# A change to a kernel

A Trainium2 kernel in raw Bass. Each change is traced through the code before it is run; then its result is given, and at the end why.

## The inputs

From the reference program:

~~~python
kernel_name = 'mk_lm_tower_d1_tok_ids1024_r4_8096b7'
~~~

The reference program's inputs, by name, type and shape:

~~~text
x: int32 [32, 128]
L0_tok_emb_W: float32 [256, 64]
L0_tok_emb_b: float32 [256]
L0_tok_Wq: float32 [256, 256]
L0_tok_bq: float32 [256]
L0_tok_Wk: float32 [256, 256]
L0_tok_bk: float32 [256]
L0_tok_Wv: float32 [256, 256]
L0_tok_bv: float32 [256]
L0_tok_Wo: float32 [256, 256]
L0_tok_bo: float32 [256]
L0_attn_Wq: float32 [256, 256]
L0_attn_Wk: float32 [256, 256]
L0_attn_Wv: float32 [256, 256]
L0_attn_Wbeta: float32 [256, 16]
L0_attn_Wg: float32 [256, 256]
L0_attn_Wout: float32 [256, 256]
L0_attn_ln_g: float32 [256]
L0_attn_ln_b: float32 [256]
L0_ffn_gate_w: float32 [32, 256]
L0_ffn_gate_b: float32 [32]
L0_ffn_w1: float32 [32, 257, 1024]
L0_ffn_w2: float32 [32, 1025, 256]
~~~

## The kernel

This version passes the check below. Parts that the changes do not touch are left out, as marked.

~~~python
import concourse.bass as bass
from concourse import mybir
from contextlib import ExitStack
F32 = mybir.dt.float32
I32 = mybir.dt.int32
ALU = mybir.AluOpType
ACT = mybir.ActivationFunctionType
AX = mybir.AxisListType
P = 128
B, T = 32, 128
E, C = 256, 64
H, D = 16, 16
X, HID, TOPK = 32, 1024, 8
KT = E // P
PAIRS = B // 2
HP = H // 2
GB = P // H
QB = P // X
QUADS = B // QB
NPROJ = 4 * E + H
HT = HID // P
EPS = 1e-5
BIG = 1e30
START = 16
class Chain:
    def __init__(self, eng, sem):
        self.eng, self.sem, self.base, self.k, self.i, self.per, self.first = eng, sem, 0, 0, None, 0, 0
# ... lines 28 to 31 left out
    def link(self, ins):
        self.k += 1
        ins.then_inc(self.sem, 1)
        self.eng.wait_ge(self.sem, self.value())
    def enter(self, i, per, first=0):
        self.base, self.k, self.i, self.per, self.first = self.base + self.k, 0, i, per, first
# ... lines 38 to 40 left out
def tower(nc, a, out):
    with ExitStack() as life:
        sems = {}
        fresh = []
        def sem(name):
            assert name not in sems, name
            sems[name] = life.enter_context(nc.semaphore(name))
            if "chain" not in name:
                fresh.append(sems[name])
            return sems[name]
        def sb(ctx, name, shape, dt=F32, side=None):
            return ctx.enter_context(nc.sbuf_tensor(name, shape, dt, **({"side": side} if side else {})))
        def pb(ctx, name, width):
            return ctx.enter_context(nc.psum_tensor(name, [P, width], F32))
# ... lines 55 to 59 left out
        m["rec_out"] = nc.dram_tensor("rec_out", [B, E, T], F32, kind="Internal").ap()
# ... lines 61 to 63 left out
        for name, shape in (("w_out", [P, KT, E]), ("ln_gb", [P, 2, KT]), ("gb", [P, 1])):
            m[name] = sb(life, name, shape)
        tables = life.enter_context(ExitStack())
        m["h_tab"] = sb(tables, "h_tab", [P, PAIRS, E], side="right")
        m["g_tab"] = sb(tables, "g_tab", [P, PAIRS, E], side="right")
        m["onehot"] = sb(tables, "onehot", [P, PAIRS, T], side="right")
        m["ao"] = [sb(tables, f"ao{i}", [P, QB, KT, T], side="right") for i in range(2)]
# ... lines 71 to 80 stand in the diff
            recurrence(nc, a, m, sem, lambda n, s, d=F32: sb(mid, n, s, d), lambda n, w: pb(mid, n, w))
        held.close()
        for name, shape in (("h2", [P, B, E]), ("picked", [P, QUADS, T]), ("merged", [P, KT, X, B]),
                            ("b1_sb", [X, HID]), ("b2_sb", [X, E])):
            m[name] = sb(life, name, shape)
        weights = life.enter_context(ExitStack())
        m["w1_sb"] = [sb(weights, "w1_sb0", [P, QB, KT, HID])]
# ... lines 88 to 106 left out
def inverse_root(nc, ch, x, y, t):
    ch.link(nc.vector.tensor_scalar(t.bitcast(I32), x.bitcast(I32), 1, None, ALU.logical_shift_right))
    ch.link(nc.vector.tensor_scalar(y.bitcast(I32), t.bitcast(I32), -1.0, float(0x5F3759DF), ALU.mult, ALU.add))
    for _ in range(3):
        ch.link(nc.vector.scalar_tensor_tensor(t, y, -0.5, y, ALU.mult, ALU.mult))
        ch.link(nc.vector.tensor_tensor(t, t, x, ALU.mult))
        ch.link(nc.vector.scalar_tensor_tensor(y, t, 1.5, y, ALU.add, ALU.mult))
def bcast_rows(vec, parts=P):
    return vec.partition_broadcast(parts)
def token_attention(nc, a, m, sem, sb):
# ... lines 117 to 119 left out
    w_nat = sb("w_nat", [P, 4, KT, E])
    w_t = sb("w_t", [P, 4, KT, E])
    bqk = sb("bqk", [P, 2, KT])
    bv_b, bo_b = sb("bv_b", [P, E]), sb("bo_b", [P, E])
    tok = sb("tok", [P, PAIRS, T], I32)
    cid = sb("cid", [P, 1])
    col_head = sb("col_head", [P, GB])
    row_half = sb("row_half", [P, 2])
    ident64 = sb("ident64", [P, C])
    cnt, stats6, same_half = m["cnt"], m["stats6"], m["same_half"]
    cnt1, absent = sb("cnt1", [P, PAIRS]), sb("absent", [P, PAIRS])
    log_diag = sb("log_diag", [P, PAIRS, C])
    logc = sb("logc", [P, PAIRS, C])
    emb_t = sb("emb_t", [P, KT, P])
    q_t = sb("q_t", [P, KT, P])
    k_t = sb("k_t", [P, KT, C])
    k_heads = sb("k_heads", [P, KT, GB, C])
    v_tab = sb("v_tab", [P, E])
    v_pair = sb("v_pair", [P, HP, 2, D])
    base = sb("base", [P, E])
    score = sb("score", [P, H, C])
# ... lines 141 to 179 stand in the diff
            pch.link(nc.gpsimd.memset(ident[:], 0.0))
            pch.link(nc.gpsimd.affine_select(out=ident[:], in_=ident[:], compare_op=ALU.not_equal, fill=1.0,
                                             base=0, pattern=[[-1, P]], channel_multiplier=1))
            for s in range(2):
                pch.link(nc.gpsimd.iota(cid[s * C:(s + 1) * C], pattern=[[0, 1]], base=0, channel_multiplier=1,
                                        allow_small_or_imprecise_dtypes=True))
            pch.link(nc.gpsimd.memset(m["mhalf"][:], -0.5))
            for s in range(2):
                pch.link(nc.gpsimd.memset(row_half[s * C:(s + 1) * C, s:s + 1], 1.0))
                pch.link(nc.gpsimd.memset(row_half[s * C:(s + 1) * C, 1 - s:2 - s], 0.0))
            pch.link(nc.gpsimd.memset(col_head[:], 1.0))
            pch.link(nc.gpsimd.affine_select(out=col_head[:], in_=col_head[:], compare_op=ALU.is_ge, fill=0.0,
# ... lines 192 to 208 stand in the diff
                                                   None, ALU.add)
            last.then_inc(emb_ok, 1)
            dve.wait_ge(masks, START + 1)
            dve.wait_ge(ld_x, START + 32)
            ch.link(nc.vector.tensor_scalar(onehot[:], tok[:], cid[:, 0:1], None, ALU.is_equal))
# ... lines 214 to 219 stand in the diff
                                               float(D) ** -0.5, ALU.add, ALU.mult)
            last.then_inc(q_ok, 1)
            for k in range(KT):
# ... lines 223 to 235 stand in the diff
            nc.vector.tensor_tensor(v_pair[:], v_tab[:].rearrange("p (g s d) -> p g s d", s=2, d=D),
                                    half.unsqueeze(3).broadcast_to([P, HP, 2, D]), ALU.mult)
# ... lines 238 to 253 stand in the diff
                                     start=ki == 0, stop=ki == KT - 1)
            for ko in range(KT):
                for ki in range(KT):
                    last = nc.tensor.matmul(ps[4][:, 2 * P + ko * C:2 * P + (ko + 1) * C],
# ... lines 258 to 278 stand in the diff
        logit = [sbx(f"logit{i}", [P, H, C]) for i in range(2)]
        prob = [sbx(f"prob{i}", [P, H * C]) for i in range(2)]
        prob_t = [sbx(f"prob_t{i}", [P, HP, P]) for i in range(2)]
        half = [sbx(f"half{i}", [P, H, C // 2]) for i in range(2)]
        quarter = [sbx(f"quarter{i}", [P, H, C // 4]) for i in range(2)]
        den = [sbx(f"den_h{i}", [P, H]) for i in range(2)]
        rden = [sbx(f"rden_h{i}", [P, H]) for i in range(2)]
# ... lines 286 to 295 left out
        def par(name):
            return [sem(f"{name}{i}") for i in range(2)]
        sc_ok, lg_ok, ex_ok, hf_ok, dn_ok, rd_ok, rr_ok, rs_mm, rs_ok = (
# ... lines 299 to 301 left out
        TURNS = PAIRS // 2
# ... lines 303 to 305 left out
        def turns(work, enter=None):
# ... lines 307 to 311 left out
        def run(eng, work, enter=None, leave=None):
            prefix = turns(work)
            next(prefix)
            with eng.Fori(2, TURNS) as t:
                if enter:
                    enter(t)
                for s in range(2):
                    work(*pairs(t, s, range(4)))
            if leave:
# ... lines 321 to 329 stand in the diff
                pool.wait_ge(ex_ok[s], START + i)
                nc.gpsimd.tensor_tensor(logit[s][:], score[:],
                                        logc[:, bass.ds(2 * i + s, 1)].broadcast_to([P, H, C]), ALU.add)\
                    .then_inc(sc_ok[s], 1)
            def partial_sums(i, s):
                p = prob[s][:].rearrange("p (h c) -> p h c", c=C)
                pool.wait_ge(ex_ok[s], START + i + 1)
                pool.wait_ge(rd_ok[s], START + i)
                nc.gpsimd.tensor_tensor(half[s][:], p[:, :, 0:C // 2], p[:, :, C // 2:], ALU.add).then_inc(hf_ok[s], 1)
# ... lines 339 to 348 left out
        def _(dve):
            ch = Chain(dve, sem("v_chain1"))
            def softmax_input(i, s):
# ... lines 352 to 354 left out
                nc.vector.tensor_tensor(logit[s][:], logit[s][:], top.unsqueeze(2).broadcast_to([P, H, C]),
                                        ALU.subtract).then_inc(lg_ok[s], 1)
            def denominators(i, s):
# ... lines 358 to 360 left out
                nc.vector.reciprocal(rden[s][:], den[s][:]).then_inc(rd_ok[s], 1)
            def normalise(i, s):
# ... lines 363 to 365 left out
                nc.vector.tensor_tensor(cx_t[s][:].rearrange("p k c -> p (k c)"), ps_c[s][:, 0:E],
                                        r_sp[s][:].rearrange("p k c -> p (k c)"), ALU.mult).then_inc(cx_ok[s], 1)
            def output(i, s):
                dve.wait_ge(y_mm[s], START + i + 1)
                dve.wait_ge(h_ok[s], START + i)
                nc.vector.tensor_tensor(yrow[s][:], ps_y[s][:, 0:E], base[:], ALU.add).then_inc(y_ok[s], 1)
# ... lines 372 to 385 left out
        def _(act):
            def exponential(i, s):
# ... lines 388 to 390 left out
                nc.scalar.activation(prob[s][:], logit[s][:].rearrange("p h c -> p (h c)"),
                                     ACT.Exp).then_inc(ex_ok[s], 1)
            def copy_prob(i, s):
                act.wait_ge(pt_mm[s], START + i + 1)
                act.wait_ge(cx_mm[s], START + i)
                nc.scalar.copy(prob_t[s][:].rearrange("p g c -> p (g c)"), ps_t[:]).then_inc(pt_ok[s], 1)
            def repeat_inverse(i, s):
                act.wait_ge(rd_ok[s], START + i + 1)
                act.wait_ge(rs_mm[s], START + i)
                nc.scalar.copy(r_rep[s][:], rden[s][:].unsqueeze(2).broadcast_to([P, H, D])).then_inc(rr_ok[s], 1)
            def copy_spread(i, s):
                act.wait_ge(rs_mm[s], START + i + 1)
                act.wait_ge(cx_ok[s], START + i)
                nc.scalar.copy(r_sp[s][:].rearrange("p k c -> p (k c)"), ps_c[s][:, E:2 * E]).then_inc(rs_ok[s], 1)
            def keep_row(i, s):
# ... lines 406 to 415 stand in the diff
                    repeat_inverse(*p1)
                if p3:
                    keep_row(*p3)
            run(nc.scalar, work)
        @block.tensor
        def _(pe):
# ... lines 422 to 435 left out
            def spread(i, s):
                pe.wait_ge(rr_ok[s], START + i + 1)
                pe.wait_ge(rs_ok[s], START + i)
                for k in range(KT):
                    last = nc.tensor.transpose(ps_c[s][:, E + k * P:E + (k + 1) * P],
                                               r_rep[s][:, k * GB:(k + 1) * GB].rearrange("p h d -> p (h d)"), ident[:])
                last.then_inc(rs_mm[s], 1)
# ... lines 443 to 447 left out
                                            start=k == 0, stop=k == KT - 1)
                last.then_inc(y_mm[s], 1)
            def work(p0, p1, p2, p3):
                if p1:
# ... lines 452 to 461 stand in the diff
TV = 2 * PAIRS
HB = E // KT // D
IB = 4
UT = 2 * IB * T
# ... lines 466 to 472 stand in the diff
    ex2 = sb("ex2", [P, PAIRS])
    mean_row, var_row = sb("mean_row", [P, PAIRS]), sb("var_row", [P, PAIRS])
    mean_b = sb("mean_b", [P, PAIRS])
# ... lines 476 to 490 stand in the diff
        ps_qk = [ctx.enter_context(nc.psum_tensor(f"ps_qk{i}", [P, 2 * E], F32)) for i in range(2)]
        ps_vg = [ctx.enter_context(nc.psum_tensor(f"ps_vg{i}", [P, 2 * E], F32)) for i in range(2)]
# ... lines 493 to 508 stand in the diff
            mean_r, var_r = mean_row[:], var_row[:]
            nc.vector.tensor_scalar(wn[:], cnt[:], 1.0 / T, None, ALU.mult)
            ch.link(row_statistics(nc, ch, stats6[:], mean_r, var_r, dm[:], 0.0))
            nc.vector.tensor_tensor(wm[:, 0], wn[:], mean_r, ALU.mult).then_inc(w_ok, 1)
            dve.wait_ge(sum_mm, START + 1)
            ch.link(nc.vector.tensor_tensor(dm[:], mean_r, ps[0][:, 0:PAIRS], ALU.subtract))
            ch.link(nc.vector.tensor_tensor(ex2[:], dm[:], dm[:], ALU.mult))
            ch.link(nc.vector.tensor_tensor(ex2[:], ex2[:], var_r, ALU.add))
            nc.vector.tensor_tensor(wm[:, 1], wn[:], ex2[:], ALU.mult).then_inc(w_ok, 1)
            nc.vector.tensor_copy(mean_b[:], ps[0][:, 0:PAIRS])
            dve.wait_ge(sum_mm, START + 2)
# ... lines 520 to 523 left out
            nc.vector.scalar_tensor_tensor(shift_b[:], mean_b[:], -1.0, rstd[:, 0], ALU.mult, ALU.mult)\
                .then_inc(sh_ok, 1)
            def rows(i, s):
                r = 2 * i + s
                dve.wait_ge(xt_mm[s], START + i)
                nc.vector.tensor_scalar(x1[s][:].unsqueeze(1), h_tab[:, bass.ds(r, 1)], mean_row[:, bass.ds(r, 1)],
                                        rstd[:, 1, bass.ds(r, 1)], ALU.subtract, ALU.mult).then_inc(x_ok[s], 1)
            def values(i, s):
                r = 2 * i + s
# ... lines 533 to 569 stand in the diff
                step(i, ahead=False)
        @block.scalar
        def _(act):
            def copy_rows(i, s):
                act.wait_ge(xt_mm[s], START + i + 1)
                act.wait_ge(vg_mm[s], START + i)
                nc.scalar.copy(x1_t[s][:].rearrange("p k c -> p (k c)"), ps_x[s][:, 0:E]).then_inc(xt_ok[s], 1)
            def activations(i, s):
# ... lines 578 to 589 stand in the diff
                h = h_tab[:, bass.ds(r, 1)].rearrange("p o e -> p (o e)")
                nc.scalar.activation(h, h, ACT.Identity, bias=shift_b[:, bass.ds(r, 1)], scale=rstd[:, 0, bass.ds(r, 1)])
            def step(i, ahead=True):
                for s in range(2):
# ... lines 594 to 598 left out
            act.wait_ge(sh_ok, START + 1)
# ... lines 600 to 605 left out
        def _(pe):
            for n in range(2):
                pe.wait_ge(w_ok, START + n + 1)
                nc.tensor.matmul(ps[n][:, 0:PAIRS], same_half[:], wm[:, n], start=True, stop=True).then_inc(sum_mm, 1)
            pe.wait_ge(ld_a, START + 16 * 5)
            def transpose_rows(i, s):
                pe.wait_ge(x_ok[s], START + i + 1)
                pe.wait_ge(xt_ok[s], START + i)
                for k in range(KT):
                    last = nc.tensor.transpose(ps_x[s][:, k * P:(k + 1) * P], x1[s][:, k * P:(k + 1) * P], ident[:])
                last.then_inc(xt_mm[s], 1)
            def project(i, s):
                pe.wait_ge(xt_ok[s], START + i + 1)
                pe.wait_ge(raw_ok[s], START + i)
# ... lines 620 to 622 left out
                last.then_inc(qk_mm[s], 1)
                pe.wait_ge(bt_ok[s], START + i)
                pe.wait_ge(vg_free[s], START + i)
# ... lines 626 to 629 left out
                last.then_inc(vg_mm[s], 1)
# ... lines 631 to 633 left out
                    if ahead:
                        transpose_rows(i + 1, s)
            for s in range(2):
                transpose_rows(0, s)
# ... lines 638 to 643 stand in the diff
            i, n = i + 1, n - 2 * UN
        while n < 0:
            i, n = i - 1, n + 2 * UN
        self.i, self.n = i, n
        self.u = 2 * UN * i + n
        self.pair, self.s = 2 * i + n // UN, n // UN
        self.v = 4 * i + n // 4
        self.k, self.block = n // 4 % 2, n % 4
        self.first = n % UN == 0
def recurrence(nc, a, m, sem, sb, pb):
    ident, onehot, tab, sel, rec_out = m["ident"], m["onehot"], m["tab"], m["sel"], m["rec_out"]
# ... lines 655 to 667 left out
    TURNS = PAIRS // 2
    with ExitStack() as ctx:
        block = ctx.enter_context(nc.Block())
        (k_ok, st_ok, q_mm, q_ok, x_mm, u_mm, a_ok, t_dve, t_pool, t_act, sc_ok, rd_ok, sm_ok, oe_ok) = (
            sem(n) for n in ("rk_ok", "rst_ok", "rq_mm", "rq_ok", "rx_mm", "ru_mm", "ra_ok", "rt_dve", "rt_pool",
                             "rt_act", "rsc_ok", "rrd_ok", "rsm_ok", "roe_ok"))
# ... lines 674 to 700 left out
        def _(pool):
            def readout(i, n):
# ... lines 703 to 705 left out
                if x.first:
                    pool.wait_ge(q_ok, START + x.pair + 1)
                nc.gpsimd.tensor_tensor(read[n % 2][:], state[n % 4][:].rearrange("p (b i t) -> p b i t", b=2, i=IB),
                                        q_pos[x.s][:, :, x.k].unsqueeze(2).broadcast_to([P, 2, IB, T]), ALU.mult)\
                    .then_inc(rd_ok, 1)
            def late_updates(i, n):
# ... lines 712 to 715 left out
                nc.gpsimd.tensor_tensor(out, feat, k_feat.rearrange("p (h j) -> p h j", j=D).unsqueeze(1)
                                        .broadcast_to([P, D // 2, HB, D]), ALU.mult).then_inc(t_pool, 1)
# ... lines 718 to 727 left out
        def _(act):
            def statics(i, n):
# ... lines 730 to 732 left out
                act.wait_ge(q_mm, START + x.pair - 1)
                nc.scalar.copy(hot[x.s][:].unsqueeze(1), onehot[:, bass.ds(x.pair, 1)])
                nc.scalar.copy(q_st[x.s][:].unsqueeze(1), tab[:, bass.ds(x.pair, 1), 0]).then_inc(st_ok, 1)
            def queries(i, n):
                x = Unit(i, n)
                act.wait_ge(q_mm, START + x.pair + 1)
                act.wait_ge(rd_ok, START + x.u - UN)
                nc.scalar.copy(q_pos[x.s][:], ps_x[:].rearrange("p (b w) -> p b w", b=2)[:, :, 0:KT * T]
                               .rearrange("p b (k t) -> p b k t", k=KT)).then_inc(q_ok, 1)
            def factors(i, n):
                x = Unit(i, n)
                act.wait_ge(x_mm, START + x.u + 1)
                act.wait_ge(sc_ok, START + x.u - 1)
                nc.scalar.activation(fac[n % 2][:].rearrange("p (n t) -> p n t", t=T)[:, :, 1:],
                                     ps_x[:].rearrange("p (n t) -> p n t", t=T)[:, :, 1:],
                                     ACT.Copy, bias=1.0, scale=-1.0).then_inc(a_ok, 1)
            def outputs(i, n):
                x = Unit(i, n)
                act.wait_ge(sm_ok, START + 4 * x.v + 4)
                if not (isinstance(x.v, int) and x.v < 2):
                    act.wait_ge(o_st[x.k], START + 64 * x.pair)
                nc.scalar.copy(osb[x.k][:], ps_o[:, x.k * 256:(x.k + 1) * 256].rearrange("p (b t) -> p b t", b=2))\
                    .then_inc(oe_ok, 1)
            def mirror(i, n):
# ... lines 757 to 759 left out
                nc.scalar.copy(rows[:, D // 2:, :, 0:D // 2],
                               rows[:, 0:D // 2, :, D // 2:].rearrange("p j h i -> p i h j")).then_inc(t_act, 1)
            def turn(i, first=False, last=False):
                for n in range(2 * UN):
                    if n % UN == 1 and not (last and n > UN):
                        statics(i, n - 1 + UN)
                    if not (last and n == 2 * UN - 1):
                        if n % UN == UN - 1:
                            queries(i, n + 1)
                        factors(i, n + 1)
                    if n % 4 == 1 and not (first and n == 1):
                        outputs(i, n - 5)
# ... lines 772 to 779 stand in the diff
                turn(i)
            turn(TURNS - 1, last=True)
            outputs(TURNS - 1, 2 * UN - 4)
        @block.vector
        def _(dve):
            ch = Chain(dve, sem("v_chain4"))
            def tables(i, n, piece):
                x = Unit(i, n)
                which, half = ((0, 0), (1, 0), (0, 1))[piece]
                dve.wait_ge(k_ok, START + x.pair + 1)
# ... lines 790 to 796 left out
            def scan(i, n):
                x = Unit(i, n)
                dve.wait_ge(a_ok, START + x.u + 1)
                dve.wait_ge(u_mm, START + x.u + 1)
                dve.wait_ge(rd_ok, START + x.u - 3)
                nc.vector.tensor_tensor_scan(state[n % 4][:], fac[n % 2][:], ps_u[n % 2][:], 0.0, ALU.mult, ALU.add)\
                    .then_inc(sc_ok, 1)
            def turn(i, last=False):
                for n in range(2 * UN):
                    scan(i, n)
                    if n % 4 < 3 and not (last and n >= 2 * UN - 4):
# ... lines 808 to 815 stand in the diff
        @block.tensor
        def _(pe):
            def keys(i, n):
                x = Unit(i, n)
                pe.wait_ge(t_dve, START + 3 * x.v)
                nc.tensor.matmul(ps_k[:], ident[:],
                                 tab[:, bass.ds(x.pair, 1), 1].rearrange("p o c -> p (o c)"),
                                 start=True, stop=True).then_inc(k_ok, 1)
            def expand(dst, col, stationary, pos):
                last = None
                for b in range(2):
                    rows = slice(b * C, (b + 1) * C)
# ... lines 828 to 837 stand in the diff
            def updates(i, n):
                x = Unit(i, n)
                if x.block == 0:
                    pe.wait_ge(t_dve, START + 3 * x.v + 2)
                if x.block == 2:
                    pe.wait_ge(t_pool, START + x.v + 1)
                pe.wait_ge(sc_ok, START + x.u - 1)
# ... lines 845 to 859 stand in the diff
                last.then_inc(x_mm, 1)
            def sums(i, n):
                x = Unit(i, n)
                pe.wait_ge(rd_ok, START + x.u + 1)
# ... lines 864 to 870 left out
            def turn(i, first=False, last=False):
                for n in range(2 * UN):
                    if not (last and n == 2 * UN - 1):
                        if n % UN == UN - 1:
                            queries(i, n + 1)
# ... lines 876 to 891 stand in the diff
            turn(TURNS - 1, last=True)
            for n in range(2 * UN - 2, 2 * UN):
                sums(TURNS - 1, n)
def table_views(m, dst, x, which, half):
    rows = slice(half * D // 2, (half + 1) * D // 2)
    feat = m["tab"][:, bass.ds(x.pair, 1), 2 + which, x.k * P:(x.k + 1) * P].rearrange("p o (h i) -> p i (o h)", i=D)
    return (dst[x.k][:, rows].rearrange("p i (h j) -> p i h j", j=D),
            feat[:, rows].unsqueeze(3).broadcast_to([P, D // 2, HB, D]))
def load_output_constants(eng, a, m, done):
# ... lines 901 to 905 left out
    for j in range(QB):
        eng.dma_start(m["gb"][j * X:(j + 1) * X], a["L0_ffn_gate_b"].unsqueeze(1)).then_inc(done, 16)
# ... lines 908 to 910 left out
def recurrent_outputs(nc, a, m, sem, sb, replace_tables):
# ... lines 912 to 934 left out
    with ExitStack() as ctx:
# ... lines 936 to 949 left out
        pch, ch = Chain(nc.gpsimd, sem("p_chain1")), Chain(nc.vector, sem("v_chain5"))
# ... lines 951 to 953 left out
        def sync_program(sp, tail):
# ... lines 955 to 962 left out
            for k in range(KT):
                sp.wait_ge(o_st[k], START + 64 * PAIRS)
# ... lines 965 to 977 left out
        def gpsimd_program(pool, tail):
            def first_root(q):
# ... lines 980 to 982 left out
                nc.gpsimd.tensor_tensor(shift[:], neg[:], rs[:, 0], ALU.mult).then_inc(o_pow, 1)
# ... lines 984 to 992 left out
        def scalar_program(act, tail):
            def copy_picks(q):
                act.wait_ge(o_pt, START + q + 1)
                nc.scalar.copy(pm_t[:], ps_m[:, 0:P]).then_inc(o_ptok, 1)
            def copy_sums(q):
                act.wait_ge(o_mm, START + q + 1)
                nc.scalar.copy(msb[:], ps_m[:, 0:E]).then_inc(o_mmc, 1)
# ... lines 1000 to 1048 left out
            if not tail:
                nc.scalar.preload_act_table(ACT.Exp)
                act.wait_ge(o_gwt, START + 1)
                nc.scalar.copy(gw_t[:], ps_l[:, 0:KT * X].rearrange("p (k x) -> p k x", k=KT)).then_inc(o_gwt_ok, 1)
                act.wait_ge(o_w, START + 16 * 8)
            each_step(tail, work)
        def vector_program(dve, tail):
# ... lines 1056 to 1062 left out
            def input_statistics(q):
# ... lines 1064 to 1067 left out
                nc.vector.tensor_scalar(ve[:, 0], mv[:, 0, :, 1], EPS, None, ALU.add).then_inc(o_bn, 1)
            def h2_statistics(q):
                dve.wait_ge(o_hc, START + q + 1)
                statistics(h2[:, QB * q:QB * (q + 1)], 1)
                nc.vector.tensor_scalar(ve[:, 1], mv[:, 1, :, 1], EPS, None, ALU.add).then_inc(o_bn2, 1)
# ... lines 1073 to 1079 left out
            def gate(q):
# ... lines 1081 to 1083 left out
                nc.vector.tensor_tensor(y, y, ps_h[:], ALU.mult).then_inc(o_y, 1)
            def softmax_input(q):
                dve.wait_ge(o_lg, START + q + 1)
                ch.link(nc.vector.tensor_scalar(lg[:], ps_l[:, 0:T], gb[:, 0:1], None, ALU.add))
                nc.vector.tensor_reduce(nmx[:], lg[:], AX.X, ALU.max, negate=True).then_inc(o_nm, 1)
            def pick(q):
# ... lines 1090 to 1096 left out
                nc.vector.scalar_tensor_tensor(picked[:, q], rep[:], 0.0, pr[:], ALU.is_lt, ALU.mult).then_inc(o_pm, 1)
# ... lines 1098 to 1233 left out
def load_w1(eng, a, x, h, dst, done):
    eng.dma_start(dst[:, :, h],
                  a["L0_ffn_w1"][bass.ds(x, QB), 0:E].rearrange("x (p k) n -> k p x n", k=KT)[h]).then_inc(done[h], 16)
# ... lines 1237 to 1241 left out
def experts(nc, a, m, sem, sb):
# ... lines 1243 to 1245 left out
    sel = [sb(f"sel{s}", [X, QB, B]) for s in range(2)]
# ... lines 1247 to 1249 left out
    with ExitStack() as ctx:
# ... lines 1251 to 1257 left out
        TURNS = X // QB // 2
        @block.scalar
        def _(act):
            def operands(i, s):
# ... lines 1262 to 1264 left out
                nc.scalar.copy(sel[s][:], ident[0:X, bass.ds(QB * q, QB)].unsqueeze(2)
                               .broadcast_to([X, QB, B])).then_inc(mq_ok, 1)
# ... lines 1267 to 1279 left out
        def _(sp):
            m["start"](sp)
            def store(q):
                sp.wait_ge(eo_ok, START + q + 1)
                sp.dma_start(exp_out[:, bass.ds(QB * q, QB)].rearrange("b x e -> x b e"),
                             eo[:, bass.ds(q, 1)].rearrange("p i e -> p (i e)")).then_inc(eo_st, 16)
# ... lines 1286 to 1307 left out
        def _(dve):
            with nc.vector.Fori(0, TURNS) as i:
                for s in range(2):
# ... lines 1311 to 1316 left out
                    nc.vector.tensor_copy(eo[:, bass.ds(2 * i + s, 1)], ps_2[s][:, 0:E].unsqueeze(1)).then_inc(eo_ok, 1)
# ... lines 1318 to 1369 left out
def combine(nc, m, sem, out):
    h2, picked, exp_out = m["h2"], m["picked"], m["exp_out"]
    with ExitStack() as ctx:
        def sbx(n, s):
            return ctx.enter_context(nc.sbuf_tensor(n, s, F32))
# ... lines 1375 to 1380 left out
        def par(name):
            return [sem(f"{name}{i}") for i in range(2)]
        f_mm, f_add, f_out = (par(n) for n in ("z_mm", "z_add", "z_out"))
        f_ld = sem("z_ld")
        TURNS = QUADS // 2
# ... lines 1386 to 1444 left out
~~~

## The check

Each version is built for the chip and then run in the instruction-level simulator with its race detector on. The run must end, and the outputs must be finite and agree with the reference within bounds. A version can fail by a data race, a semaphore race, a deadlock, NaN or inf, wrong values, a read of memory that it has not written, or a refusal by the build. The simulator fills memory that was never written with NaN and refuses most reads of bytes that still belong to an earlier tile.

## Change 1, to the kernel above

~~~diff
--- before.py
+++ after.py
@@ -71,10 +71,14 @@
         m["sel"] = sb(tables, "sel", [P, 4, 32], side="right")
         for name, shape in (("cnt", [P, PAIRS]), ("stats6", [P, PAIRS, 6]), ("same_half", [P, P]), ("gw", [X, E])):
             m[name] = sb(tables, name, shape, side="right")
+        held = life.enter_context(ExitStack())
+        m["w_all"] = sb(held, "w_all", [P, KT, NPROJ])
         with ExitStack() as front:
             token_attention(nc, a, m, sem, lambda n, s, d=F32: sb(front, n, s, d))
-        held = life.enter_context(ExitStack())
         m["tab"] = sb(held, "tab", [P, PAIRS, 4, E])
+        for name, shape in (("newton", [P, 4 * H]), ("norm2", [P, 2, 2 * H]), ("rnorm", [P, 2, 2 * H]),
+                            ("sq", [P, 2, 2 * H, D]), ("beta", [P, PAIRS, H])):
+            m[name] = sb(held, name, shape)
         with ExitStack() as front:
             recurrent_inputs(nc, a, m, sem, lambda n, s, d=F32: sb(front, n, s, d))
         with ExitStack() as mid:
@@ -141,39 +145,51 @@
     with ExitStack() as ctx:
         ps = [ctx.enter_context(nc.psum_tensor(f"s_ps{i}", [P, 512], F32)) for i in range(8)]
         block = ctx.enter_context(nc.Block())
-        ld_w, ld_e, ld_x = sem("ld_w"), sem("ld_e"), sem("ld_x")
-        iota_done, masks, mset = sem("iota_done"), sem("masks"), sem("mset")
-        w_tp, w_cp = sem("w_tp"), sem("w_cp")
+        ld_w = [sem(f"ld_w{n}") for n in range(4)]
+        ld_e, ld_bq, ld_bv, ld_x = (sem(n) for n in ("ld_e", "ld_bq", "ld_bv", "ld_x"))
+        masks, w_tp, w_cp = sem("masks"), sem("w_tp"), sem("w_cp")
         emb_ok, q_mm, q_ok, k_ok = (sem(n) for n in ("emb_ok", "q_mm", "q_ok", "k_ok"))
         s_mm, e_tp, c_dg, c_mm, c1_ok, ln_ok = (sem(n) for n in ("s_mm", "e_tp", "c_dg", "c_mm", "c1_ok", "ln_ok"))
         vch = sem("v_chain0")
         @block.sync
         def _(sp):
-            m["start"](sp)
+            def weights(n):
+                w = ("L0_tok_Wq", "L0_tok_Wk", "L0_tok_Wv", "L0_tok_Wo")[n]
+                sp.dma_start(w_nat[:, n], a[w].rearrange("(k p) i -> p k i", p=P)).then_inc(ld_w[n], 16)
+            for n in range(2):
+                weights(n)
             for s in range(2):
                 src = a["x"].rearrange("(r s) t -> s r t", s=2)[s]
                 sp.dma_start(tok[s * C:(s + 1) * C], src.partition_broadcast(C)).then_inc(ld_x, 16)
-            for n, w in enumerate(("L0_tok_Wq", "L0_tok_Wk", "L0_tok_Wv", "L0_tok_Wo")):
-                sp.dma_start(w_nat[:, n], a[w].rearrange("(k p) i -> p k i", p=P)).then_inc(ld_w, 16)
+            for n in range(2, 4):
+                weights(n)
+            m["start"](sp)
         @block.scalar
         def _(act):
             act.dma_start(emb_w[:], a["L0_tok_emb_W"].rearrange("(k p) c -> p k c", p=P)).then_inc(ld_e, 16)
             act.dma_start(emb_bc[:], a["L0_tok_emb_b"].rearrange("(k p) -> p k", p=P), allow_slow_non_contiguous=True).then_inc(ld_e, 16)
-            act.dma_start(bqk[:, 0], a["L0_tok_bq"].rearrange("(k p) -> p k", p=P), allow_slow_non_contiguous=True).then_inc(ld_e, 16)
-            act.dma_start(bqk[:, 1], a["L0_tok_bk"].rearrange("(k p) -> p k", p=P), allow_slow_non_contiguous=True).then_inc(ld_e, 16)
-            act.dma_start(bv_b[:], bcast_rows(a["L0_tok_bv"])).then_inc(ld_e, 16)
-            act.dma_start(bo_b[:], bcast_rows(a["L0_tok_bo"])).then_inc(ld_e, 16)
-            for n in range(4):
+            act.dma_start(bqk[:, 0], a["L0_tok_bq"].rearrange("(k p) -> p k", p=P), allow_slow_non_contiguous=True).then_inc(ld_bq, 16)
+            act.dma_start(bqk[:, 1], a["L0_tok_bk"].rearrange("(k p) -> p k", p=P), allow_slow_non_contiguous=True).then_inc(ld_bq, 16)
+            act.dma_start(bv_b[:], bcast_rows(a["L0_tok_bv"])).then_inc(ld_bv, 16)
+            act.dma_start(bo_b[:], bcast_rows(a["L0_tok_bo"])).then_inc(ld_bv, 16)
+            nc.scalar.preload_act_table(ACT.Ln)
+            def copy_weights(n):
                 act.wait_ge(w_tp, START + n + 1)
                 nc.scalar.copy(w_t[:, n], ps[n][:].rearrange("p (k o) -> p k o", k=KT)).then_inc(w_cp, 1)
+            for n in range(2):
+                copy_weights(n)
             act.wait_ge(c1_ok, START + 1)
             nc.scalar.activation(cnt1[:], cnt1[:], ACT.Ln).then_inc(ln_ok, 1)
-            for k in range(KT):
-                act.wait_ge(s_mm, START + k + 1)
-                nc.scalar.copy(score[:, k * GB:(k + 1) * GB], ps[2 + k][:].rearrange("p (h c) -> p h c", c=C))
+            for n in range(2, 4):
+                copy_weights(n)
+            act.wait_ge(ln_ok, START + 1)
+            nc.scalar.preload_act_table(ACT.Exp)
             for k in range(2):
                 act.wait_ge(c_mm, START + k + 1)
                 nc.scalar.copy(logc[:, k * PAIRS // 2:(k + 1) * PAIRS // 2], ps[6 + k][:].rearrange("p (r c) -> p r c", c=C))
+            for k in range(KT):
+                act.wait_ge(s_mm, START + k + 1)
+                nc.scalar.copy(score[:, k * GB:(k + 1) * GB], ps[k][:].rearrange("p (h c) -> p h c", c=C))
         @block.gpsimd
         def _(pool):
             pch = Chain(pool, sem("p_chain0"))
@@ -192,17 +208,17 @@
                                              base=0, pattern=[[-D, GB]], channel_multiplier=1))
             pch.link(nc.gpsimd.affine_select(out=col_head[:], in_=col_head[:], compare_op=ALU.is_ge, fill=0.0,
                                              base=D - 1, pattern=[[D, GB]], channel_multiplier=-1))
-            pch.link(nc.gpsimd.memset(m["sel"][:], 0.0))
-            for q in range(4):
-                pch.link(nc.gpsimd.tensor_copy(m["sel"][:, q].rearrange("p (h q) -> p h q", q=4)[:, :, q], col_head[:]))
             pch.link(nc.gpsimd.memset(same_half[:], 0.0))
             for s in range(2):
                 pch.link(nc.gpsimd.memset(same_half[s * C:(s + 1) * C, s * C:(s + 1) * C], 1.0))
             nc.gpsimd.tensor_tensor(ident64[:], ident[:, 0:C], ident[:, C:P], ALU.add).then_inc(masks, 1)
+            pch.link(nc.gpsimd.memset(m["sel"][:], 0.0))
+            for q in range(4):
+                pch.link(nc.gpsimd.tensor_copy(m["sel"][:, q].rearrange("p (h q) -> p h q", q=4)[:, :, q], col_head[:]))
         @block.vector
         def _(dve):
             ch = Chain(dve, vch)
-            dve.wait_ge(ld_e, START + 96)
+            dve.wait_ge(ld_e, START + 32)
             for k in range(KT):
                 for s in range(2):
                     last = nc.vector.tensor_scalar(emb_t[:, k, s * C:(s + 1) * C], emb_w[:, k], emb_bc[:, k:k + 1],
@@ -214,6 +230,11 @@
             ch.link(nc.vector.reduce_sum(cnt[:], onehot[:], AX.X))
             nc.vector.tensor_scalar(cnt1[:], cnt[:], 1.0, None, ALU.max).then_inc(c1_ok, 1)
             nc.vector.tensor_scalar(absent[:], cnt[:], 1.0, 0.0, ALU.subtract, ALU.min)
+            dve.wait_ge(ln_ok, START + 1)
+            ch.link(nc.vector.scalar_tensor_tensor(cnt1[:], absent[:], BIG, cnt1[:], ALU.mult, ALU.add))
+            nc.vector.tensor_tensor(log_diag[:], ident64[:].unsqueeze(1).broadcast_to([P, PAIRS, C]),
+                                    cnt1[:].unsqueeze(2).broadcast_to([P, PAIRS, C]), ALU.mult).then_inc(c_dg, 1)
+            dve.wait_ge(ld_bq, START + 32)
             dve.wait_ge(q_mm, START + 1)
             for k in range(KT):
                 last = nc.vector.tensor_scalar(q_t[:, k], ps[4][:, k * P:(k + 1) * P], bqk[:, 0, k:k + 1],
@@ -223,13 +244,9 @@
                 ch.link(nc.vector.tensor_scalar(k_t[:, k], ps[4][:, 2 * P + k * C:2 * P + (k + 1) * C],
                                                 bqk[:, 1, k:k + 1], None, ALU.add))
             for k in range(KT):
-                last = nc.vector.tensor_tensor(k_heads[:, k], k_t[:, k].unsqueeze(1).broadcast_to([P, GB, C]),
-                                               col_head[:].unsqueeze(2).broadcast_to([P, GB, C]), ALU.mult)
-            last.then_inc(k_ok, 1)
-            dve.wait_ge(ln_ok, START + 1)
-            ch.link(nc.vector.scalar_tensor_tensor(cnt1[:], absent[:], BIG, cnt1[:], ALU.mult, ALU.add))
-            nc.vector.tensor_tensor(log_diag[:], ident64[:].unsqueeze(1).broadcast_to([P, PAIRS, C]),
-                                    cnt1[:].unsqueeze(2).broadcast_to([P, PAIRS, C]), ALU.mult).then_inc(c_dg, 1)
+                nc.vector.tensor_tensor(k_heads[:, k], k_t[:, k].unsqueeze(1).broadcast_to([P, GB, C]),
+                                        col_head[:].unsqueeze(2).broadcast_to([P, GB, C]), ALU.mult).then_inc(k_ok, 1)
+            dve.wait_ge(ld_bv, START + 32)
             dve.wait_ge(e_tp, START + 1)
             ch.link(nc.vector.tensor_tensor(v_tab[:], ps[5][:, 0:E], bv_b[:], ALU.add))
             half = row_half[:].unsqueeze(1)
@@ -238,16 +255,18 @@
             ch.link(nc.vector.tensor_tensor(base[:], ps[5][:, E:2 * E], bo_b[:], ALU.add))
         @block.tensor
         def _(pe):
-            pe.wait_ge(masks, START + 1)
-            for n in range(4):
-                pe.wait_ge(ld_w, START + 16 * 4)
+            def transpose_weights(n):
+                pe.wait_ge(ld_w[n], START + 16)
                 for ki in range(KT):
                     for ko in range(KT):
                         last = nc.tensor.transpose(ps[n][:, ki * E + ko * P:ki * E + (ko + 1) * P],
                                                    w_nat[:, n, ko, ki * P:(ki + 1) * P], ident[:])
                 last.then_inc(w_tp, 1)
+            pe.wait_ge(masks, START + 1)
+            for n in range(2):
+                transpose_weights(n)
             pe.wait_ge(emb_ok, START + 1)
-            pe.wait_ge(w_cp, START + 4)
+            pe.wait_ge(w_cp, START + 2)
             for ko in range(KT):
                 for ki in range(KT):
                     nc.tensor.matmul(ps[4][:, ko * P:(ko + 1) * P], w_t[:, 0, ki, ko * P:(ko + 1) * P], emb_t[:, ki],
@@ -258,21 +277,24 @@
                                             w_t[:, 1, ki, ko * P:(ko + 1) * P], emb_t[:, ki, 0:C],
                                             start=ki == 0, stop=ki == KT - 1)
             last.then_inc(q_mm, 1)
+            for n in range(2, 4):
+                transpose_weights(n)
+            pe.wait_ge(c_dg, START + 1)
+            for k in range(2):
+                nc.tensor.matmul(ps[6 + k][:], same_half[:],
+                                 log_diag[:, k * PAIRS // 2:(k + 1) * PAIRS // 2].rearrange("p r c -> p (r c)"),
+                                 start=True, stop=True).then_inc(c_mm, 1)
+            pe.wait_ge(q_ok, START + 1)
+            for k in range(KT):
+                pe.wait_ge(k_ok, START + k + 1)
+                nc.tensor.matmul(ps[k][:], q_t[:, k], k_heads[:, k].rearrange("p h c -> p (h c)"),
+                                 start=True, stop=True).then_inc(s_mm, 1)
+            pe.wait_ge(w_cp, START + 3)
             for ki in range(KT):
                 nc.tensor.matmul(ps[5][:, 0:E], emb_t[:, ki], w_t[:, 2, ki], start=ki == 0, stop=ki == KT - 1)
             for k in range(KT):
                 last = nc.tensor.transpose(ps[5][:, E + k * P:E + (k + 1) * P], emb_t[:, k], ident[:])
             last.then_inc(e_tp, 1)
-            pe.wait_ge(q_ok, START + 1)
-            pe.wait_ge(k_ok, START + 1)
-            for k in range(KT):
-                nc.tensor.matmul(ps[2 + k][:], q_t[:, k], k_heads[:, k].rearrange("p h c -> p (h c)"),
-                                 start=True, stop=True).then_inc(s_mm, 1)
-            pe.wait_ge(c_dg, START + 1)
-            for k in range(2):
-                nc.tensor.matmul(ps[6 + k][:], same_half[:],
-                                 log_diag[:, k * PAIRS // 2:(k + 1) * PAIRS // 2].rearrange("p r c -> p (r c)"),
-                                 start=True, stop=True).then_inc(c_mm, 1)
     with ExitStack() as ctx:
         def sbx(n, s):
             return ctx.enter_context(nc.sbuf_tensor(n, s, F32))
@@ -321,9 +343,15 @@
                 leave()
             for _ in prefix:
                 pass
+        ld_a = sem("ld_a")
+        m["ld_a"] = ld_a
         @block.sync
         def _(sp):
             m["start"](sp)
+            w_all = m["w_all"]
+            for n, w in enumerate(("L0_attn_Wq", "L0_attn_Wk", "L0_attn_Wv", "L0_attn_Wg")):
+                sp.dma_start(w_all[:, :, n * E:(n + 1) * E], a[w].rearrange("(k p) o -> p k o", p=P)).then_inc(ld_a, 16)
+            sp.dma_start(w_all[:, :, 4 * E:], a["L0_attn_Wbeta"].rearrange("(k p) o -> p k o", p=P)).then_inc(ld_a, 16)
         @block.gpsimd
         def _(pool):
             def logits(i, s):
@@ -406,10 +434,10 @@
                 act.wait_ge(y_ok[s], START + i + 1)
                 nc.scalar.copy(h_tab[:, bass.ds(2 * i + s, 1)], yrow[s][:].unsqueeze(1)).then_inc(h_ok[s], 1)
             def work(p0, p1, p2, p3):
+                if p2:
+                    copy_spread(*p2)
                 if p1:
                     copy_prob(*p1)
-                if p2:
-                    copy_spread(*p2)
                 if p0:
                     exponential(*p0)
                 if p1:
@@ -452,10 +480,10 @@
                     context(*p1)
                 if p2:
                     project(*p2)
+                if p1:
+                    spread(*p1)
                 if p0:
                     transpose_prob(*p0)
-                if p1:
-                    spread(*p1)
             run(nc.tensor, work)
 UN = 8
 UNITS = PAIRS * UN
@@ -466,7 +494,7 @@
 def recurrent_inputs(nc, a, m, sem, sb):
     ident, h_tab, g_tab = m["ident"], m["h_tab"], m["g_tab"]
     cnt, stats6, same_half, tab = m["cnt"], m["stats6"], m["same_half"], m["tab"]
-    w_all = sb("w_all", [P, KT, NPROJ])
+    w_all, ld_a = m["w_all"], m["ld_a"]
     wn = sb("wn", [P, PAIRS])
     wm = sb("wm", [P, 2, PAIRS])
     dm = sb("dm", [P, PAIRS])
@@ -476,15 +504,12 @@
     varb = sb("varb", [P, 2, PAIRS])
     rstd = sb("rstd", [P, 2, PAIRS])
     shift_b = sb("shift_b", [P, PAIRS])
-    newton = sb("newton", [P, 4 * H])
-    norm2, rnorm = sb("norm2", [P, 2, 2 * H]), sb("rnorm", [P, 2, 2 * H])
-    sq = sb("sq", [P, 2, 2 * H, D])
+    newton, norm2, rnorm, sq, beta = (m[n] for n in ("newton", "norm2", "rnorm", "sq", "beta"))
     with ExitStack() as ctx:
         def sbx(n, s):
             return ctx.enter_context(nc.sbuf_tensor(n, s, F32))
         x1 = [sbx(f"x1_{i}", [P, E]) for i in range(2)]
         x1_t = [sbx(f"x1_t{i}", [P, KT, P]) for i in range(2)]
-        beta = [sbx(f"beta{i}", [P, H]) for i in range(2)]
         sig = [sbx(f"sig{i}", [P, E]) for i in range(2)]
         ps = [ctx.enter_context(nc.psum_tensor(f"st_ps{i}", [P, 512], F32)) for i in range(2)]
         ps_x = [ctx.enter_context(nc.psum_tensor(f"ps_x{i}", [P, 512], F32)) for i in range(2)]
@@ -493,16 +518,13 @@
         block = ctx.enter_context(nc.Block())
         def par(name):
             return [sem(f"{name}{i}") for i in range(2)]
-        ld_a, w_ok, sum_mm, sh_ok, rd_ok = (sem(n) for n in ("ld_a", "w_ok", "sum_mm", "sh_ok", "rd_ok"))
-        x_ok, xt_mm, xt_ok, qk_mm, vg_mm, raw_ok, bt_ok, sg_ok, vg_free, tb_ok = (
-            par(n) for n in ("x_ok", "xt_mm", "xt_ok", "qk_mm", "vg_mm", "raw_ok", "bt_ok", "sg_ok", "vg_free", "tb_ok"))
+        w_ok, sum_mm, sh_ok, rd_ok = (sem(n) for n in ("w_ok", "sum_mm", "sh_ok", "rd_ok"))
+        x_ok, xt_mm, xt_ok, qk_mm, vg_mm, raw_ok, bt_ok, sg_ok, vg_free = (
+            par(n) for n in ("x_ok", "xt_mm", "xt_ok", "qk_mm", "vg_mm", "raw_ok", "bt_ok", "sg_ok", "vg_free"))
         TURNS = PAIRS // 2
         @block.sync
         def _(sp):
             m["start"](sp)
-            for n, w in enumerate(("L0_attn_Wq", "L0_attn_Wk", "L0_attn_Wv", "L0_attn_Wg")):
-                sp.dma_start(w_all[:, :, n * E:(n + 1) * E], a[w].rearrange("(k p) o -> p k o", p=P)).then_inc(ld_a, 16)
-            sp.dma_start(w_all[:, :, 4 * E:], a["L0_attn_Wbeta"].rearrange("(k p) o -> p k o", p=P)).then_inc(ld_a, 16)
         @block.vector
         def _(dve):
             ch = Chain(dve, sem("v_chain3"))
@@ -533,37 +555,32 @@
                 dve.wait_ge(sg_ok[s], START + i + 1)
                 nc.vector.tensor_tensor(tab[:, bass.ds(r, 1), 3].rearrange("p o (h d) -> p (o h) d", d=D),
                                         ps_vg[s][:, 0:E].rearrange("p (h d) -> p h d", d=D),
-                                        beta[s][:].unsqueeze(2).broadcast_to([P, H, D]), ALU.mult)
+                                        beta[:, bass.ds(r, 1)].rearrange("p o h -> p (o h)").unsqueeze(2).broadcast_to([P, H, D]), ALU.mult)
                 nc.vector.tensor_tensor(g_tab[:, bass.ds(r, 1)], ps_vg[s][:, E:].unsqueeze(1), sig[s][:].unsqueeze(1),
                                         ALU.mult).then_inc(vg_free[s], 1)
             def norms(i):
                 for s in range(2):
                     dve.wait_ge(raw_ok[s], START + i + 1)
-                both = [v[:].rearrange("p s h -> p (s h)") for v in (norm2, rnorm)]
-                nc.vector.reduce_sum(both[0], sq[:].rearrange("p s h d -> p (s h) d"), AX.X).then_inc(rd_ok, 1)
+                nc.vector.reduce_sum(norm2[:].rearrange("p s h -> p (s h)"), sq[:].rearrange("p s h d -> p (s h) d"),
+                                     AX.X).then_inc(rd_ok, 1)
+            def roots(i):
                 dve.wait_ge(rd_ok, START + i + 1)
-                ch.link(nc.vector.tensor_scalar(both[0], both[0], 1e-24, None, ALU.max))
-                inverse_root(nc, ch, both[0], both[1], newton[:])
-            def table(i, s):
-                r = 2 * i + s
-                qk = tab[:, bass.ds(r, 1), 0:2].rearrange("p o j (h d) -> p (o j h) d", d=D)
-                ch.link(nc.vector.tensor_tensor(qk, qk, rnorm[:, s].unsqueeze(2).broadcast_to([P, 2 * H, D]), ALU.mult))
-                nc.vector.tensor_tensor(tab[:, bass.ds(r, 1), 2].rearrange("p o (h d) -> p (o h) d", d=D),
-                                        tab[:, bass.ds(r, 1), 1].rearrange("p o (h d) -> p (o h) d", d=D),
-                                        beta[s][:].unsqueeze(2).broadcast_to([P, H, D]), ALU.mult).then_inc(tb_ok[s], 1)
+                inverse_norms(nc, ch, m)
             def step(i, ahead=True):
                 for s in range(2):
                     values(i, s)
                     if ahead:
                         rows(i + 2, s)
                 norms(i)
-                for s in range(2):
-                    table(i, s)
+                if i is not TURNS - 1:
+                    roots(i)
+                    for s in range(2):
+                        ch.link(class_rows(nc, ch, m, 2 * i + s, s))
             for i in range(2):
                 for s in range(2):
                     rows(i, s)
             with nc.vector.Fori(0, TURNS - 2) as i:
-                ch.enter(i, 1 + 11 + 2)
+                ch.enter(i, 1 + 11 + 4)
                 step(i)
             ch.leave(TURNS - 2)
             for i in range(TURNS - 2, TURNS):
@@ -578,12 +595,13 @@
                 r = 2 * i + s
                 act.wait_ge(qk_mm[s], START + i + 1)
                 act.wait_ge(rd_ok, START + i)
-                act.wait_ge(tb_ok[s], START + i)
                 nc.scalar.square(sq[:, s], ps_qk[s][:].rearrange("p (h d) -> p h d", d=D))
                 nc.scalar.copy(tab[:, bass.ds(r, 1), 0:2].rearrange("p o j c -> p (o j c)"), ps_qk[s][:])\
                     .then_inc(raw_ok[s], 1)
                 act.wait_ge(vg_mm[s], START + i + 1)
-                nc.scalar.activation(beta[s][:], ps[s][:, 0:H], ACT.Sigmoid).then_inc(bt_ok[s], 1)
+                act.wait_ge(vg_free[s], START + i)
+                nc.scalar.activation(beta[:, bass.ds(r, 1)].rearrange("p o h -> p (o h)"), ps[s][:, 0:H], ACT.Sigmoid)\
+                    .then_inc(bt_ok[s], 1)
                 nc.scalar.activation(sig[s][:], ps_vg[s][:, E:], ACT.Sigmoid).then_inc(sg_ok[s], 1)
             def hidden_rows(i, s):
                 r = 2 * i + s
@@ -638,6 +656,18 @@
             with nc.tensor.Fori(0, TURNS - 1) as i:
                 step(i)
             step(TURNS - 1, ahead=False)
+def inverse_norms(nc, ch, m):
+    both = [m[n][:].rearrange("p s h -> p (s h)") for n in ("norm2", "rnorm")]
+    ch.link(nc.vector.tensor_scalar(both[0], both[0], 1e-24, None, ALU.max))
+    inverse_root(nc, ch, both[0], both[1], m["newton"][:])
+def class_rows(nc, ch, m, r, s):
+    tab, rnorm = m["tab"], m["rnorm"]
+    qk = tab[:, bass.ds(r, 1), 0:2].rearrange("p o j (h d) -> p (o j h) d", d=D)
+    ch.link(nc.vector.tensor_tensor(qk, qk, rnorm[:, s].unsqueeze(2).broadcast_to([P, 2 * H, D]), ALU.mult))
+    beta = m["beta"][:, bass.ds(r, 1)].rearrange("p o h -> p (o h)")
+    return nc.vector.tensor_tensor(tab[:, bass.ds(r, 1), 2].rearrange("p o (h d) -> p (o h) d", d=D),
+                                   tab[:, bass.ds(r, 1), 1].rearrange("p o (h d) -> p (o h) d", d=D),
+                                   beta.unsqueeze(2).broadcast_to([P, H, D]), ALU.mult)
 class Unit:
     def __init__(self, i, n):
         while n >= 2 * UN:
@@ -772,8 +802,8 @@
                     if n % 4 == 2 and not (last and n > 2 * UN - 4):
                         mirror(i, n + 2)
             statics(0, 0)
+            factors(0, 0)
             queries(0, 0)
-            factors(0, 0)
             mirror(0, 0)
             turn(0, first=True)
             with nc.scalar.Fori(1, TURNS - 1) as i:
@@ -808,8 +838,12 @@
                         tables(i, n - n % 4 + 4, n % 4)
             for f in fac:
                 ch.link(nc.vector.memset(f[:].rearrange("p (n t) -> p n t", t=T)[:, :, 0], 0.0))
-            for piece in range(3):
+            for piece in (0, 1, 2):
                 tables(0, 0, piece)
+            inverse_norms(nc, ch, m)
+            for s in range(2):
+                last = class_rows(nc, ch, m, PAIRS - 2 + s, s)
+            ch.link(last)
             with nc.vector.Fori(0, TURNS - 1) as i:
                 turn(i)
             turn(TURNS - 1, last=True)
@@ -828,10 +862,10 @@
                     last = nc.tensor.matmul(dst[:, b * 512 + col * T:b * 512 + (col + 1) * T], stationary[rows],
                                             pos[rows], start=True, stop=True)
                 return last
-            def queries(i, n):
+            def queries(i, n, opening=False):
                 x = Unit(i, n)
                 pe.wait_ge(st_ok, START + x.pair + 1)
-                pe.wait_ge(a_ok, START + x.u)
+                pe.wait_ge(a_ok, START + x.u + opening)
                 for k in range(KT):
                     last = expand(ps_x, k, q_st[x.s][:, k * P:(k + 1) * P], hot[x.s])
                 last.then_inc(q_mm, 1)
@@ -845,15 +879,17 @@
                 for ii in range(IB):
                     last = expand(ps_u[n % 2], ii, utab[x.k][:, IB * x.block + ii], hot[x.s])
                 last.then_inc(u_mm, 1)
-            def factors(i, n):
+            def factors(i, n, opening=False):
                 x = Unit(i, n)
                 if x.block % 2 == 0:
                     pe.wait_ge(t_dve, START + 3 * x.v + (3 if x.block else 1))
                 if x.block == 2:
                     pe.wait_ge(t_act, START + x.v + 1)
-                if x.first:
+                if opening and x.first:
+                    pe.wait_ge(st_ok, START + x.pair + 1)
+                elif opening or x.first:
                     pe.wait_ge(q_ok, START + x.pair + 1)
-                else:
+                if not x.first:
                     pe.wait_ge(a_ok, START + x.u)
                 for ii in range(IB):
                     last = expand(ps_x, ii, xtab[x.k][:, IB * x.block + ii], hot[x.s])
@@ -876,16 +912,16 @@
                             updates(i, n + 1)
                             factors(i, n + 1)
                         else:
-                            factors(i, n + 1)
+                            factors(i, n + 1, opening=first and n == 0)
                             updates(i, n + 1)
                     if n % UN == 3 and not (last and n > UN):
                         keys(i, n - 3 + UN)
                     if not (first and n < 2):
                         sums(i, n - 2)
             keys(0, 0)
-            queries(0, 0)
+            factors(0, 0, opening=True)
             updates(0, 0)
-            factors(0, 0)
+            queries(0, 0, opening=True)
             turn(0, first=True)
             with nc.tensor.Fori(1, TURNS - 1) as i:
                 turn(i)
~~~

### Trace

1. The hunks in diff order.
 - Allocation: `held` opens before the first `front`. `w_all` is allocated there, and `tab` is followed by `newton`, `norm2`, `rnorm`, `sq`, `beta`.
 - token_attention, loads: `ld_w` becomes four semaphores, `ld_bq` and `ld_bv` split off `ld_e`, and `m["start"](sp)` moves to the end of the sync program.
 - Scalar: Ln is preloaded, the weight copies split 2+2 around the Ln, and scores are read from `ps[k]`.
 - Gpsimd: `sel` is filled after `masks`.
 - Vector: the first wait drops to `ld_e` +32, the `cnt1`/`log_diag` work moves up right after `absent`, and `k_ok` rises once per k.
 - Tensor: the order is weights 0-1, q/k, weights 2-3, counts into `ps[6]`, `ps[7]`, scores into `ps[0]`, `ps[1]`, then v/e into `ps[5]`.
 - Second block: `w_all` is loaded on `ld_a`, `copy_spread` comes before `copy_prob`, and `spread` before `transpose_prob`.
 - recurrent_inputs: `tb_ok` is gone, `beta` is indexed by pair, and the last turn's roots are deferred.
 - recurrence: the opening order becomes factors then queries, and the deferred roots run on Vector.

2. Space. The held growth is 8320 (`w_all`) + 256·3 + 4096 + 1024 = 14208 bytes, beside `tab` 65536, so 79744. The right-side tables are 16384·2 + 8192·2 + 512 + 64 + 384 + 512 + 1024 = 51648. The recurrence tiles, sized from their uses, are utab/xtab 32768, state 16384, fac 8192, read 8192, hot 1024, q_st 2048, q_pos 4096 and osb 2048, giving 74752. With about 2.6 KB of lasting tiles the sum is near 208.7 KB in decimal, against about 212,800 bytes of usable space. The declaring lines are left out, so this is only an estimate; it fits by roughly 4 KB.

3. Does moving `m["start"](sp)` lose increments? Its body is left out. In the earlier text the ACT queue already issued DMAs on `ld_e` with no order against it, so concurrent DMA increments were already part of that design. No instruction before it in the new sync program waits, so it is always reached. Nothing printed shows a fault here.

4. Load semaphores. `ld_e` now has two DMAs, and `dve.wait_ge(ld_e, START + 32)` takes both. `ld_bq` and `ld_bv` each get 32 and are waited at +32. Each `ld_w[n]` carries one DMA and is waited at +16. Every wait needs the full count, so no partial DMA completion can satisfy one.

5. PSUM in the first block. Scores now overwrite `ps[0]` and `ps[1]`, which held the transposes of weights 0 and 1. PE has passed `pe.wait_ge(w_cp, START + 2)`, after both copies. `w_t[:, 2]` is the third copy, and `pe.wait_ge(w_cp, START + 3)` covers it. Counts go to banks 6 and 7, untouched otherwise. ACT reads `ps[k]` only after `s_mm`.

6. The moved Vector lines. Which instructions lie between the write of `absent` and its read? The new sequence is:
 `ch.link(nc.vector.reduce_sum(cnt[:], onehot[:], AX.X))`
 `nc.vector.tensor_scalar(cnt1[:], cnt[:], 1.0, None, ALU.max).then_inc(c1_ok, 1)`
 `nc.vector.tensor_scalar(absent[:], cnt[:], 1.0, 0.0, ALU.subtract, ALU.min)`
 `dve.wait_ge(ln_ok, START + 1)`
 `ch.link(nc.vector.scalar_tensor_tensor(cnt1[:], absent[:], BIG, cnt1[:], ALU.mult, ALU.add))`
 The `absent` instruction carries no increment and no link.

7. Does the `ln_ok` wait order it indirectly? `ln_ok` rises when ACT's Ln ends. That Ln waits on `c1_ok`, and `c1_ok` is raised by the `cnt1` instruction, the one before `absent`. So the chain cnt1 → c1_ok → Ln → ln_ok → read passes around `absent`. The ACT copies of weights 0 and 1 before the Ln depend on PE and the loads, not on `absent` either.

8. Does queue order on Vector suffice? The Trainium skill, on the Vector engine's drain, says that the drain does not make a same-engine read-after-write safe; it reports stale data between consecutive instructions and calls for a semaphore. Here writer and reader are neighbours on the engine, with only a sequencer wait between them. The bytes are `absent`, [128, 16] fp32.

9. Where was the order before? In the old text the read came after `ch.link(nc.vector.tensor_scalar(k_t[:, k], ...))` and the `q_t` work. The linked `k_t` instructions followed `absent` in Vector's in-order queue, and the engine waited for their completion. The move puts the read ahead of those links. The write and the read of `absent` are therefore unordered.

10. Remaining Vector lines of the block. `cnt1` is linked before `log_diag`, which raises `c_dg`. `k_heads` follows the linked `k_t`, and each half raises `k_ok`, which PE takes as `START + k + 1`. `ident64`, `cid` and `col_head` all come before `masks`, which Vector has waited for. These close.

11. Second block. `ld_a` is created before the sync program, so it exists when `m["start"]` is called. Its five DMAs give 80, and PE in recurrent_inputs waits `START + 16 * 5`. On the reorder, `copy_spread(*p2)` needs `rs_mm` from the `spread` of the previous slot. `spread(*p1)` needs `rr_ok` from `repeat_inverse(*p1)`, which waits on `rd_ok`, not on `transpose_prob(*p0)`. No cycle shows in the printed lines.

12. recurrent_inputs. Links per turn are 1 (max) + 11 (root) + 4 (two `class_rows`, two each), matching `ch.enter(i, 1 + 11 + 4)`. ACT writes `tab` and `beta` rows by pair, so dropping `tb_ok` frees nothing that is shared. `sq` is still held by `rd_ok` at START + i, and `sig` by `vg_free`. The last turn, i = 7, skips its roots and leaves `norm2` for the next block.

13. Recurrence opening. PE `factors(0, 0, opening=True)` waits `st_ok` and `t_dve`. ACT `factors(0, 0)` raises `a_ok` to START + 1, which frees `ps_x` for PE `queries` with `x.u + opening`. PE `factors(0, 1, opening=True)` then waits `q_ok` at START + 1. Vector's roots for pairs 14 and 15 are linked before the turns, and PE reads those rows only much later. This holds.

14. Weighing. The unordered pair on `absent` exists on every schedule, because no semaphore path joins the two instructions, and it comes in the first block. The space estimate is the only other doubt, and it fits. The forecast is that the race detector reports the write of `absent` against its read in the `scalar_tensor_tensor`.

Verdict before the run: it fails with a data race (chance of passing: 6 in 100).

### Result

The version failed with a data race.

~~~text
RaceCondition: Single-core race (core 0)
READ(absent) without proper synchronization with prior op WRITE(absent) which is DVE instruction #8, but this READ is only synchronized with DVE instructions through #7.
Prior Instruction I-167 : DVE TensorScalarPtr out=[dt.float32@absent_set:[[16, 128], [1, 16]]] in=[dt.float32@cnt_set:[[16, 128], [1, 16]], 1, 0] op0=AluOpType.subtract reverse0=False op1=AluOpType.min reverse1=False apply_transpose=False is_tensor_scalar_addr=False is_scalar_tensor_tensor=False is_tensor_tensor_scan=False negate_second_output=False 
Current Instruction I-169 : DVE TensorScalarPtr wait:S[ln_ok]>=17 out=[dt.float32@cnt1_set:[[16, 128], [1, 16]]] in=[dt.float32@absent_set:[[16, 128], [1, 16]], 1000000000000000000000000000000, dt.float32@cnt1_set:[[16, 128], [1, 16]]] op0=AluOpType.mult reverse0=False op1=AluOpType.add reverse1=False apply_transpose=False is_tensor_scalar_addr=False is_scalar_tensor_tensor=True is_tensor_tensor_scan=False negate_second_output=False  update:S[v_chain0]++1
~~~

## Trying a fix

Step 6 found this fault, and steps 7 to 9 ruled out other cover. The message's WRITE, I-167, DVE instruction #8, is the `absent` line; its READ, I-169, waits `ln_ok` >= 17, which reaches only #7, `cnt1`. Linking the write supplies the missing completion wait.

~~~diff
--- before.py
+++ after.py
@@ -230,5 +230,5 @@
             ch.link(nc.vector.reduce_sum(cnt[:], onehot[:], AX.X))
             nc.vector.tensor_scalar(cnt1[:], cnt[:], 1.0, None, ALU.max).then_inc(c1_ok, 1)
-            nc.vector.tensor_scalar(absent[:], cnt[:], 1.0, 0.0, ALU.subtract, ALU.min)
+            ch.link(nc.vector.tensor_scalar(absent[:], cnt[:], 1.0, 0.0, ALU.subtract, ALU.min))
             dve.wait_ge(ln_ok, START + 1)
             ch.link(nc.vector.scalar_tensor_tensor(cnt1[:], absent[:], BIG, cnt1[:], ALU.mult, ALU.add))
~~~

The link raises `v_chain0` on completion of `absent` and makes Vector wait for it before the `scalar_tensor_tensor`. The chain counts its own links, and this block has no loop on it, so no fixed count shifts. `c1_ok` rises earlier, so Ln does not depend on the new wait. The run got past the build, which answers the space doubt. The remaining risk is a later fault in the reordered attention or recurrence opening, partly in left-out lines; a pass is likelier. Chance of passing: 77 in 100.

The patched version passed the check.

The run confirms that the link cures the reported fault and that no second one shows in the check; the patched version was not run on a chip. All reordering of the change stays. It gives up only Vector's freedom to go on before `absent` completes, just ahead of a wait for `ln_ok`. No run tested the change's other hunks one by one.

## Why change 1 failed

A wait on an increment raised by a compute instruction orders a reader behind that instruction and the compute instructions before it in its queue, not behind the next one. The Trainium skill's Vector engine page asks for a semaphore on a same-engine read-after-write. Before the change, the linked `k_t` instructions protected the read.

Whether a chip would read stale values is unclear: the measured stale cases had no wait in between, while here the Ln round trip probably outlasts a 16-column write.

The trace in hindsight. Steps 6 to 9 decided it and hold; step 7, which shows the path passing around `absent`, is the one that the message repeats. Recounted and right: 14208, 51648, 79744 and 74752 bytes in step 2, the 16 links per turn in step 12, and `ld_a` reaching 80 in step 11. Steps 2 and 3 rest partly on left-out lines, as they say, and step 11 limits itself to printed ones. The patched version, which differs from the failing one only in the link, passed, so the space, `m["start"]`, reordering and opening doubts are settled for the check, though not for a chip.

To carry over. When a consumer on the Vector engine is moved up next to its producer, check that an explicit drain stands between them or that some wait before the consumer leads back, directly or through other engines, to the completion of that producer or of a later Vector compute instruction, since a wait that leads back only to the instruction before the producer leaves the producer unordered.
